# Attention phase: deeper lag between the Tensor and Vector engines, with re-packed PSUM banks

A Trainium2 kernel in raw Bass, reviewed for correctness before it was run.

## The reference

~~~python
import numpy as np
import jax
import jax.numpy as jnp
def _softmax(x, axis=-1):
    return jax.nn.softmax(x, axis=axis)
def _gelu(x):
    return jax.nn.gelu(x, approximate=True)
def _silu(x):
    return jax.nn.silu(x)
def _sigmoid(x):
    return jax.nn.sigmoid(x)
def _layernorm(x, axis=-1, eps=1e-05):
    m = jnp.mean(x, axis=axis, keepdims=True)
    v = jnp.var(x, axis=axis, keepdims=True)
    return (x - m) / jnp.sqrt(v + eps)
def _scatter_add(tgt, idx, src, axis=0):
    return tgt.at[idx].add(src)
def _segment_sum(src, seg, n):
    return jax.ops.segment_sum(src, seg, n)
kernel_name = 'mk_gnn_preln_d2_gnn_r8_45853c'
def setup_inputs(seed: int=0):
    np.random.seed(seed)
    _w = jnp.asarray
    def _rec_inputs():
        import jax
        import jax.numpy as jnp
        _gk = jax.random.key(seed)
        x = -0.0005121 + 1.001 * jax.random.normal(jax.random.fold_in(_gk, 1), (6250, 64), jnp.float32)
        src = jax.random.randint(jax.random.fold_in(_gk, 2), (200000,), 0, 6250, jnp.int32)
        dst = jnp.minimum((6250 * jax.random.uniform(jax.random.fold_in(_gk, 3), (200000,)) ** 2.0).astype(jnp.int32), 49999)
        _o = jnp.argsort(dst, stable=True)
        src = src[_o]
        dst = dst[_o]
        edge_attr_64 = -8.16379e-05 + 0.999858 * jax.random.normal(jax.random.fold_in(_gk, 12), (200000, 64), jnp.float32)
        return (x, src, dst, edge_attr_64)
    x, src, dst, edge_attr_64 = _rec_inputs()
    def _L0_gnn_setup():
        import jax, jax.numpy as jnp
        import numpy as np
        N = 6250
        E = 100000
        DIN = 64
        DEMB = 64
        H = 4
        DH = DEMB // H
        DFFN = DIN
        SLOPE = 0.2
        key = jax.random.key(seed)
        ks = jax.random.split(key, 9)
        s = 0.05
        return {'node_attr': jax.random.normal(ks[0], (N, DIN), jnp.float32), 'edge_index': jax.random.randint(ks[1], (E, 2), 0, N, dtype=jnp.int32), 'Wl': jax.random.normal(ks[2], (DEMB, DIN), jnp.float32) * s, 'Wr': jax.random.normal(ks[3], (DEMB, DIN), jnp.float32) * s, 'att': jax.random.normal(ks[4], (1, H, DH), jnp.float32) * s, 'W1': jax.random.normal(ks[5], (DFFN, DEMB + DIN), jnp.float32) * s, 'b1': jnp.zeros((DFFN,), jnp.float32), 'W2': jax.random.normal(ks[6], (DEMB, DFFN), jnp.float32) * s, 'b2': jnp.zeros((DEMB,), jnp.float32)}
    _L0_gnn_all = _L0_gnn_setup()
    _L0_gnn_in = {k: v for k, v in _L0_gnn_all.items() if k in ('Wl', 'Wr', 'att', 'W1', 'b1', 'W2', 'b2')}
    del _L0_gnn_all
    def _L1_gnn_setup():
        import jax, jax.numpy as jnp
        import numpy as np
        N_NODES = 12500
        N_EDGES = 200000
        EMB = 64
        BN_EPS = 1e-05
        key = jax.random.key(seed)
        ks = jax.random.split(key, 8)
        node_feats = jax.random.normal(ks[0], (N_NODES, EMB), dtype=jnp.float32)
        edge_feats = jax.random.normal(ks[1], (N_EDGES, EMB), dtype=jnp.float32)
        src = jax.random.randint(ks[2], (N_EDGES,), 0, N_NODES, dtype=jnp.int32)
        dst = jax.random.randint(ks[3], (N_EDGES,), 0, N_NODES, dtype=jnp.int32)
        lim1 = 1.0 / np.sqrt(EMB)
        lim2 = 1.0 / np.sqrt(2 * EMB)
        W1 = jax.random.uniform(ks[4], (EMB, 2 * EMB), minval=-lim1, maxval=lim1, dtype=jnp.float32)
        b1 = jax.random.uniform(ks[5], (2 * EMB,), minval=-lim1, maxval=lim1, dtype=jnp.float32)
        W2 = jax.random.uniform(ks[6], (2 * EMB, EMB), minval=-lim2, maxval=lim2, dtype=jnp.float32)
        b2 = jax.random.uniform(ks[7], (EMB,), minval=-lim2, maxval=lim2, dtype=jnp.float32)
        bn_gamma = jnp.ones((EMB,), dtype=jnp.float32)
        bn_beta = jnp.zeros((EMB,), dtype=jnp.float32)
        return {'node_feats': node_feats, 'edge_feats': edge_feats, 'src': src, 'dst': dst, 'W1': W1, 'b1': b1, 'W2': W2, 'b2': b2, 'bn_gamma': bn_gamma, 'bn_beta': bn_beta}
    _L1_gnn_all = _L1_gnn_setup()
    _L1_gnn_in = {k: v for k, v in _L1_gnn_all.items() if k in ('W1', 'b1', 'W2', 'b2', 'bn_gamma', 'bn_beta')}
    del _L1_gnn_all
    return {'x': x, 'src': src, 'dst': dst, 'edge_attr_64': edge_attr_64, 'L0_gnn_Wl': _L0_gnn_in['Wl'], 'L0_gnn_Wr': _L0_gnn_in['Wr'], 'L0_gnn_att': _L0_gnn_in['att'], 'L0_gnn_W1': _L0_gnn_in['W1'], 'L0_gnn_b1': _L0_gnn_in['b1'], 'L0_gnn_W2': _L0_gnn_in['W2'], 'L0_gnn_b2': _L0_gnn_in['b2'], 'L1_gnn_W1': _L1_gnn_in['W1'], 'L1_gnn_b1': _L1_gnn_in['b1'], 'L1_gnn_W2': _L1_gnn_in['W2'], 'L1_gnn_b2': _L1_gnn_in['b2'], 'L1_gnn_bn_gamma': _L1_gnn_in['bn_gamma'], 'L1_gnn_bn_beta': _L1_gnn_in['bn_beta']}
def reference(x, src, dst, edge_attr_64, L0_gnn_Wl, L0_gnn_Wr, L0_gnn_att, L0_gnn_W1, L0_gnn_b1, L0_gnn_W2, L0_gnn_b2, L1_gnn_W1, L1_gnn_b1, L1_gnn_W2, L1_gnn_b2, L1_gnn_bn_gamma, L1_gnn_bn_beta):
    import jax
    import jax.numpy as jnp
    def _L0_gnn_ref(node_attr, edge_index, Wl, Wr, att, W1, b1, W2, b2):
        import jax, jax.numpy as jnp
        import numpy as np
        N = 6250
        E = 100000
        DIN = 64
        DEMB = 64
        H = 4
        DH = DEMB // H
        DFFN = DIN
        SLOPE = 0.2
        ngl = (node_attr @ Wl.T).reshape(N, H, DH)
        ngr = (node_attr @ Wr.T).reshape(N, H, DH)
        idx = jnp.concatenate([edge_index, edge_index[:, ::-1]], axis=0)
        src, dst = (idx[:, 0], idx[:, 1])
        gl = ngl[src]
        gr = ngr[dst]
        score = (att * jax.nn.leaky_relu(gl + gr, SLOPE)).sum(-1)
        m = jax.ops.segment_max(score, src, num_segments=N)
        ex = jnp.exp(score - m[src])
        denom = jax.ops.segment_sum(ex, src, num_segments=N)
        alpha = ex / (denom[src] + 1e-16)
        out = jax.ops.segment_sum(gr * alpha[:, :, None], src, num_segments=N)
        out = out.reshape(N, H * DH)
        h = jnp.concatenate([out, node_attr], axis=1)
        h = jax.nn.gelu(h @ W1.T + b1, approximate=False)
        return h @ W2.T + b2
    def _L1_gnn_ref(node_feats, edge_feats, src, dst, W1, b1, W2, b2, bn_gamma, bn_beta):
        import jax, jax.numpy as jnp
        import numpy as np
        N_NODES = 12500
        N_EDGES = 200000
        EMB = 64
        BN_EPS = 1e-05
        n_nodes = node_feats.shape[0]
        msg = node_feats[src] + edge_feats
        agg = jax.ops.segment_sum(msg, dst, num_segments=n_nodes)
        h = jax.nn.relu(agg @ W1 + b1) @ W2 + b2
        mean = jnp.mean(h, axis=0)
        var = jnp.mean(jnp.square(h - mean), axis=0)
        h = (h - mean) * jax.lax.rsqrt(var + BN_EPS) * bn_gamma + bn_beta
        return h
    edge_index_t = jnp.stack([src, dst], axis=1)
    h = jnp.maximum(_layernorm(x, axis=-1), 0.0)
    x = x + _L0_gnn_ref(h, edge_index_t, L0_gnn_Wl, L0_gnn_Wr, L0_gnn_att, L0_gnn_W1, L0_gnn_b1, L0_gnn_W2, L0_gnn_b2)
    h = jnp.maximum(_layernorm(x, axis=-1), 0.0)
    x = x + _L1_gnn_ref(h, edge_attr_64, src, dst, L1_gnn_W1, L1_gnn_b1, L1_gnn_W2, L1_gnn_b2, L1_gnn_bn_gamma, L1_gnn_bn_beta)
    return x
_drawn_inputs = setup_inputs
def setup_inputs(seed=0):
    import zlib
    import numpy as np
    out = dict(_drawn_inputs(seed))
    spreads = {'L0_gnn_b1': (0.0, 0.1),
     'L0_gnn_b2': (0.0, 0.1),
     'L1_gnn_bn_gamma': (1.0, 0.2),
     'L1_gnn_bn_beta': (0.0, 0.1)}
    factors = {'L0_gnn_Wl': 64.0,
     'L0_gnn_Wr': 2.783,
     'L0_gnn_att': 34.984,
     'L1_gnn_b1': 8.0,
     'L1_gnn_b2': 64.0}
    for name, (base, spread) in spreads.items():
        noise = np.random.default_rng([zlib.crc32(name.encode()), seed]).standard_normal(out[name].shape)
        drawn = base * np.exp(spread * noise) if base else spread * noise
        out[name] = jnp.asarray(drawn.astype(out[name].dtype))
    for name, factor in factors.items():
        out[name] = (out[name] * factor).astype(out[name].dtype)
    return out
~~~

## The kernel before

This version passed the check below.

Parts that the change does not touch are left out, as marked.

~~~python
from contextlib import ExitStack
import numpy as np
import concourse.bass as bass
from concourse import mybir
F32 = mybir.dt.float32
BF16 = mybir.dt.bfloat16
I32 = mybir.dt.int32
ALU = mybir.AluOpType
ACT = mybir.ActivationFunctionType
AX = mybir.AxisListType
P = 128
N, E, D = 6250, 200000, 64
HEADS = 4
DH = D // HEADS
SLOPE = 0.2
LN_EPS = 1e-5
BN_EPS = 1e-5
BLOCKS = -(-N // P)
LAST = N - (BLOCKS - 1) * P
EDGE_TILES = 8
EDGE_GROUP = EDGE_TILES * P
EDGE_GROUPS = -(-E // EDGE_GROUP)
FULL_EDGES = (EDGE_GROUPS - 1) * EDGE_GROUP
TAIL_PARTS = (E - FULL_EDGES) // EDGE_TILES
EDGE_COLS = EDGE_GROUPS * EDGE_TILES
FULL_COLS = EDGE_COLS - EDGE_TILES
GROUP_TILES = 4
GROUP = GROUP_TILES * P
LOG_P, LOG_ROW = 7, 12
ROW = 1 << LOG_ROW
SORT_LOG = LOG_P + LOG_ROW
NODE_BITS = 13
NODE_MASK = (1 << NODE_BITS) - 1
KEY_BIT = 1 << (2 * NODE_BITS + 1)
NO_KEY = float(np.array([KEY_BIT | ((1 << 2 * NODE_BITS) - 1)], np.int32).view(np.float32)[0])
CHUNKS = 13
CHUNK_ROWS = 32
GROUPS = 832
assert GROUPS * GROUP >= 2 * E + BLOCKS * (GROUP - 1) and GROUPS * GROUP <= 1 << SORT_LOG
TILES = GROUPS * GROUP_TILES
CHUNK_GROUPS = GROUPS // CHUNKS
CHUNK_TILES = TILES // CHUNKS
ROW_TILES = CHUNK_TILES // CHUNK_ROWS
SCAN = ROW_TILES * P
STEP_GROUPS = 2
STEP_TILES = STEP_GROUPS * GROUP_TILES
STEP = STEP_TILES * P
STEPS = GROUPS // STEP_GROUPS
CHUNK_STEPS = STEPS // CHUNKS
GATHER_SLOTS = 8
PAD = GATHER_SLOTS * STEP_TILES
SORTED_STEPS = (1 << SORT_LOG) // STEP
FAR = 8192.0
BIG = 1e30
ACCW = DH + 1
SHIFT = 16384
def at_least(eng, sem, value):
    if isinstance(value, int) and value <= 0:
        return
    eng.wait_ge(sem, value)
def load_blocks(eng, tile, dram, sem):
# ... lines 62 to 77 left out
def layernorm_steps(m, chain, dve, x, h, square, s_var, s_std, turn):
    chain.link(nc_reduce(dve, m.mean[:, :], x[:, :, :]))
    chain.link(dve.tensor_scalar(m.mean[:, :], m.mean[:, :], 1.0 / D, None, ALU.mult))
    spread = m.mean[:, :].unsqueeze(2).to_broadcast([P, BLOCKS, D])
    chain.link(dve.tensor_tensor(h[:, :, :], x[:, :, :], spread, ALU.subtract))
    chain.link(dve.tensor_tensor(square[:, :, :], h[:, :, :], h[:, :, :], ALU.mult))
# ... lines 84 to 90 left out
    chain.link(dve.tensor_tensor(m.rstd[:, :], m.rstd[:, :], m.mean[:, :], ALU.mult))
    spread = m.rstd[:, :].unsqueeze(2).to_broadcast([P, BLOCKS, D])
    return dve.scalar_tensor_tensor(h[:, :, :], h[:, :, :], 0.0, spread, ALU.max, ALU.mult)
def nc_reduce(dve, out, in_, op=ALU.add):
    return dve.tensor_reduce(out, in_, AX.X, op)
def build(nc, t, out, stop=None):
    with ExitStack() as whole:
        m = Memory()
        m.nc, m.t, m.out = nc, t, out
        def sb(name, shape, dt, ctx=whole):
            return ctx.enter_context(nc.sbuf_tensor(name, shape, dt))
        def sem(name):
            return whole.enter_context(nc.semaphore(name))
        m.sb, m.sem = sb, sem
        m.bank = [whole.enter_context(nc.psum_tensor(f"bank{i}", [P, 512], F32)) for i in range(8)]
        m.gr_table = nc.dram_tensor("gr_table", (N, D), F32).ap()
        m.h2_table = nc.dram_tensor("h2_table", (N, D), F32).ap()
        m.gr_rows = nc.dram_tensor("gr_rows", (STEPS, P, STEP_TILES * D), F32).ap()
        m.place_rows = nc.dram_tensor("place_rows", (SORTED_STEPS, STEP), BF16).ap()
        m.pen_rows = nc.dram_tensor("pen_rows", (SORTED_STEPS, SCAN), BF16).ap()
        m.h = sb("h_sb", [P, BLOCKS, D], F32)
        m.src = sb("src_sb", [P, EDGE_COLS], I32)
        m.dst = sb("dst_sb", [P, EDGE_COLS], I32)
        m.ident = sb("ident", [P, P], F32)
        m.ident_bf = sb("ident_bf", [P, P], BF16)
# ... lines 116 to 122 left out
        m.w2t = sb("w2t", [D, D], F32)
        m.b2_l0 = sb("b2_l0", [P, D], F32)
        m.w1_l1 = sb("w1_l1", [D, 2 * D], F32)
        m.b1_l1 = sb("b1_l1", [2 * D, 1], F32)
        m.w2_l1 = sb("w2_l1", [2 * D, D], F32)
        m.cols_l1 = sb("cols_l1", [D, 3], F32)
        m.mean = sb("mean", [P, BLOCKS], F32)
        m.var = sb("var", [P, BLOCKS], F32)
        m.rstd = sb("rstd", [P, BLOCKS], F32)
        m.blk_i = sb("blk_i", [1, GROUPS + 2 * STEP_GROUPS], I32)
        m.blk_f = sb("blk_f", [1, GROUPS], F32)
        m.step_of = sb("step_of", [1, EDGE_GROUPS + 1], I32)
        m.first_of = sb("first_of", [1, EDGE_GROUPS], I32)
        m.shift = sb("shift", [1, EDGE_GROUPS], I32)
        m.acc = sb("acc", [P, BLOCKS, HEADS * ACCW], F32)
        layer0, keys_ctx = (whole.enter_context(ExitStack()) for _ in range(2))
        m.gl_parts = sb("gl_parts", [P, BLOCKS, 3 * D], BF16, layer0)
        m.place = sb("place", [P, TILES + PAD], F32, layer0)
        m.row_of = sb("row_of", [P, TILES + PAD], I32, layer0)
        m.keys = [sb("keys0", [P, ROW], F32, keys_ctx), sb("keys1", [P, ROW], F32, keys_ctx)]
        with ExitStack() as ctx:
            prepare(m, ctx)
        if stop == "prepare":
            return m
        with ExitStack() as ctx:
            final = sort(m, ctx)
        if stop == "sort":
            return m
        with ExitStack() as ctx:
            decode(m, ctx, final)
        keys_ctx.close()
        if stop == "decode":
            return m
        with ExitStack() as ctx:
            attention(m, ctx)
        layer0.close()
        if stop == "attention":
            return m
        m.x = sb("x_sb", [P, BLOCKS, D], F32)
        m.agg = sb("agg", [P, BLOCKS, D], F32)
# ... lines 163 to 166 left out
        if stop == "nodes0":
            return m
        with ExitStack() as ctx:
            messages(m, ctx)
        with ExitStack() as ctx:
            message_nodes(m, ctx)
        return m
def prepare(m, ctx):
    nc, t, sb, sem, bank = m.nc, m.t, m.sb, m.sem, m.bank
# ... lines 176 to 185 left out
    counts = sb("counts", [P, BLOCKS], F32, ctx)
    room = sb("room", [P, BLOCKS], I32, ctx)
    room_f = sb("room_f", [P, BLOCKS], F32, ctx)
    ends = sb("ends", [P, BLOCKS], F32, ctx)
    end_col = sb("end_col", [BLOCKS, 1], F32, ctx)
    span = sb("span", [P, 2, EDGE_GROUPS], F32, ctx)
    spans = sb("spans", [P, 2, EDGE_GROUPS], F32, ctx)
    span_i = sb("span_i", [1, 2, EDGE_GROUPS], I32, ctx)
    blocks_f = sb("blocks_f", [1, 2, EDGE_GROUPS], F32, ctx)
    step_f = sb("step_f", [1, EDGE_GROUPS + 1], F32, ctx)
    bias = sb("bias", [P, BLOCKS], F32, ctx)
    iota_group = sb("iota_group", [BLOCKS, GROUPS], F32, ctx)
    past = sb("past", [BLOCKS, GROUPS], F32, ctx)
    ordinal = sb("ordinal", [P, GROUP_TILES], F32, ctx)
    pad_key = sb("pad_key", [P, BLOCKS], I32, ctx)
    unused = sb("unused", [P, BLOCKS, GROUP_TILES], I32, ctx)
    junk, junk_act = (m.keys[1][:, i * ROW // 2:(i + 1) * ROW // 2].bitcast(BF16)[:, 0:2 * EDGE_COLS] for i in range(2))
    s_init = sem("s_init")
# ... lines 204 to 222 left out
    VECTOR_COUNTS = 28
    with nc.Block() as block:
# ... lines 225 to 238 left out
        def _(act):
# ... lines 240 to 254 left out
            for r, (b, n) in enumerate(rounds):
# ... lines 256 to 261 left out
                nc.scalar.copy(gl[:, b:b + n, :], terms[:, :, 0, :])
                nc.scalar.copy(gr[:, b:b + n, :], terms[:, :, 1, :]).then_inc(s_lr, 1)
            act.wait_ge(s_src_f, 1)
            for b in range(VECTOR_COUNTS, BLOCKS):
# ... lines 266 to 415 left out
def sort(m, ctx):
# ... lines 417 to 426 left out
    HALF = ROW // 2
# ... lines 428 to 430 left out
    with nc.Block() as block:
# ... lines 432 to 435 left out
        def _(dve):
            c = Chain(dve, s_chain)
            at = 0
            def one_pass(distance, at, lo=0, n=ROW):
                va, vb = (m.keys[i][:, lo:lo + n].rearrange("p (a two c) -> p two a c", two=2, c=distance)
                          for i in (at, 1 - at))
                dve.tensor_tensor(vb[:, 0], va[:, 0], va[:, 1], ALU.min)
                c.link(dve.tensor_tensor(vb[:, 1], va[:, 0], va[:, 1], ALU.max))
            def one_pass_by_runs(distance, at, run):
                form = "p (a way b two c) -> p way two a b c"
                sizes = dict(way=2, two=2, b=run // (2 * distance), c=distance)
# ... lines 447 to 450 left out
                c.link(last)
            def passes(distances, at, lo, n):
                for i, distance in enumerate(distances):
                    one_pass(distance, (at + i) % 2, lo, n)
# ... lines 455 to 468 left out
            for stage in range(LOG_ROW, SORT_LOG + 1):
# ... lines 470 to 492 left out
                else:
# ... lines 494 to 502 left out
                    at = 1 - at
            m.sorted_in = at
        @block.tensor
        def _(pe):
# ... lines 507 to 516 left out
        def _(act):
            for n in range(turns):
                for k in range(2 * banks):
                    act.wait_ge(s_tr, n * 2 * banks + k + 1)
                    nc.scalar.copy(m.keys[1 - held[n]][:, 512 * k:512 * (k + 1)], bank[k][:, :]).then_inc(s_moved, 1)
    return m.sorted_in
def decode(m, ctx, final):
    nc, sb, sem, bank = m.nc, m.sb, m.sem, m.bank
    keys, spare = m.keys[final], m.keys[1 - final]
    seg = sb("seg", [P, ROW], F32, ctx)
    seg_i = sb("seg_i", [P, ROW], I32, ctx)
    place_r = sb("place_r", [P, ROW], BF16, ctx)
    pen_r = sb("pen_r", [P, ROW], BF16, ctx)
# ... lines 530 to 541 left out
    def tile_view(tile, k):
        return tile[:, 0:TILES].rearrange("p (r j) -> p j r", j=squares)[:, 4 * k:4 * k + 4, :]
    with nc.Block() as block:
        @block.sync
# ... lines 546 to 567 left out
        def _(dve):
            c = Chain(dve, s_chain)
            key = keys[:, :].bitcast(I32)
            c.link(dve.memset(before[:, :], -1.0))
            c.link(dve.tensor_single_scalar(seg_i[:, :], key, NODE_MASK, ALU.bitwise_and))
            c.link(dve.tensor_scalar(pad_f[:, :], seg_i[:, :], float(NODE_MASK), None, ALU.is_equal))
            c.link(dve.tensor_scalar(seg_i[:, :], key, NODE_BITS, NODE_MASK, ALU.logical_shift_right, ALU.bitwise_and))
            dve.scalar_tensor_tensor(seg[:, :], seg_i[:, :], 2.0, pad_f[:, :], ALU.mult, ALU.add).then_inc(s_seg, 1)
# ... lines 576 to 584 left out
            dve.wait_ge(s_pen_r, 1)
            key = key_t[:, :].bitcast(I32)
            pad_t, place = seg_i[:, 0:TILES], spare[:, 0:TILES].bitcast(I32)
            c.link(dve.tensor_single_scalar(pad_t, key, NODE_MASK, ALU.bitwise_and))
            c.link(dve.tensor_scalar(m.row_of[:, 0:TILES], pad_t, float(N - 1), None, ALU.min))
            c.link(dve.tensor_scalar(m.place[:, 0:TILES], pad_t, float(NODE_MASK), FAR, ALU.is_equal, ALU.mult))
            c.link(dve.tensor_scalar(place, key, NODE_BITS, P - 1, ALU.logical_shift_right, ALU.bitwise_and))
            c.link(dve.tensor_tensor(m.place[:, 0:TILES], m.place[:, 0:TILES], place, ALU.add))
            dve.memset(m.place[:, TILES:TILES + PAD], 0.0)
            c.link(dve.memset(m.row_of[:, TILES:TILES + PAD], 0))
def attention(m, ctx):
    nc, sb, sem, bank = m.nc, m.sb, m.sem, m.bank
    U = GATHER_SLOTS
    V = 4
    outer = CHUNK_STEPS // U
    SW = STEP_TILES * D
    PAIRS = STEP_TILES * HEADS
    rows = [sb(f"rows{k}", [P, STEP_TILES, D], F32, ctx) for k in range(U)]
    rows2 = [sb(f"rows_again{k}", [P, STEP_TILES, D], F32, ctx) for k in range(V)]
    stage = [sb(f"stage{k}", [P, STEP_TILES], I32, ctx) for k in range(U)]
    place_b = [sb(f"place_b{k}", [P, STEP], BF16, ctx) for k in range(V)]
    hot_t = [sb(f"hot_t{k}", [P, STEP], BF16, ctx) for k in range(2)]
    hot2 = [sb(f"hot_sum{k}", [P, STEP_TILES, P], F32, ctx) for k in range(2)]
    z = sb("z", [P, STEP_TILES, D], F32, ctx)
    leaky = sb("leaky", [P, STEP_TILES, D], F32, ctx)
    weighed = sb("weighed", [P, STEP_TILES, D], F32, ctx)
    terms = [sb(f"terms{k}", [P, PAIRS, ACCW], F32, ctx) for k in range(2)]
    scores = sb("scores", [P, CHUNK_TILES, HEADS], F32, ctx)
    weights = sb("weights", [P, CHUNK_TILES, HEADS], F32, ctx)
    score_s = sb("score_s", [P, SCAN], F32, ctx)
    pen_s = sb("pen_s", [P, SCAN + 1], BF16, ctx)
    fore = sb("fore", [P, SCAN], F32, ctx)
    top = sb("top", [P, SCAN], F32, ctx)
    edge_cols = sb("edge_cols", [P, 4], F32, ctx)
    init = sb("init", [P, 2], F32, ctx)
    least = sb("least", [1, HEADS, CHUNK_ROWS + 1], F32, ctx)
# ... lines 621 to 636 left out
    s_load = [sem(f"s_load{k}") for k in range(V)]
    s_place = [sem(f"s_place{k}") for k in range(V)]
    s_hot = sem("s_hot")
    s_step = sem("s_step")
    s_z, s_leaky, s_weighed = sem("s_z"), sem("s_leaky"), sem("s_weighed")
    s_score = sem("s_score")
    s_dve_wait = sem("s_dve_wait")
    s_terms = sem("s_terms")
    s_acc = sem("s_acc")
    s_chain = sem("s_att_dve")
    s_pens = sem("s_pens")
# ... lines 648 to 656 left out
    SCAN_LINKS = 24
    HALF = ROW_TILES // 2
    class Part:
        def __init__(self, c):
            known = isinstance(c, int)
            self.c = c
            self.score = not known or c < CHUNKS
            self.sum = not known or c >= 1
    def loop(eng, part, body):
        body(part, part.c * outer, True)
        with eng.Fori(part.c * outer + 1, part.c * outer + outer) as j:
            body(part, j, False)
    def walk(eng, turn):
        for c in range(2):
            turn(Part(c))
        with eng.Fori(2, CHUNKS) as c:
            turn(Part(c))
        turn(Part(CHUNKS))
    def place_loads(j, k):
        return (j * (U // V) + k // V + 1) * 16
    with nc.Block() as block:
        @block.gpsimd
        def _(pool):
            def body(j):
                for k in range(U):
                    q = U * j + k
                    at_least(pool, s_store[k], j * 16)
                    at_least(pool, s_z, q - U + 1)
                    pool.wait_ge(s_staged, q + 1)
                    pool.sem_inc(s_pool, 1)
                    for g in range(STEP_TILES):
                        pool.indirect_dma_start(rows[k][:, g, :], None, m.gr_table[:, :],
                                                bass.IndirectOffsetOnAxis(stage[k][:, g:g + 1], 0)).then_inc(s_gath[k], 16)
            body(0)
            with pool.Fori(1, CHUNKS * outer) as j:
                body(j)
        @block.sync
        def _(sp):
            def load_place(q, slot):
                sp.dma_start(place_b[slot][:, :], m.place_rows[bass.ds(q, 1), :].to_broadcast([P, STEP])
                             ).then_inc(s_place[slot], 16)
            def body(part, j, first):
                for k in range(U):
                    q, r = U * j + k, U * j + k - CHUNK_STEPS
                    if part.sum:
                        at_least(sp, s_terms, r - V + 1)
                        sp.dma_start(rows2[k % V][:, :, :].rearrange("p g f -> p (g f)"),
                                     m.gr_rows[bass.ds(r, 1), :, :].rearrange("q p f -> p (q f)")
                                     ).then_inc(s_load[k % V], 16)
                    if part.score:
                        sp.wait_ge(s_hot, q + 1)
                        load_place(q + V, k % V)
                        sp.wait_ge(s_gath[k], (j + 1) * 16 * STEP_TILES)
                        sp.dma_start(m.gr_rows[bass.ds(q, 1), :, :].rearrange("q p f -> p (q f)"),
                                     rows[k][:, :, :].rearrange("p g f -> p (g f)")).then_inc(s_store[k], 16)
            for q in range(V):
                load_place(q, q)
            def turn(part):
                loop(sp, part, body)
                if part.score:
                    for k in range(U):
                        sp.wait_ge(s_store[k], (part.c * outer + outer) * 16)
                    sp.sem_inc(s_sp, 1)
            walk(sp, turn)
            for q in range(V):
                sp.wait_ge(s_place[q], (STEPS // V + 1) * 16)
        @block.tensor
        def _(pe):
            def left(q, slot):
                blks = [pe.value_load(m.blk_i[0:1, bass.ds(q * STEP_GROUPS + i, 1)], min_val=0, max_val=BLOCKS - 1)
                        for i in range(STEP_GROUPS)]
                pe.wait_ge(s_hot, q + 1)
                at_least(pe, s_z, q - 1)
                for g in range(STEP_TILES):
                    for part in range(3):
                        last = pe.matmul(bank[slot][:, g * D:(g + 1) * D], hot_t[slot][:, g * P:(g + 1) * P],
                                         m.gl_parts[:, bass.ds(blks[g // GROUP_TILES], 1), part * D:(part + 1) * D
                                                    ].rearrange("p b f -> p (b f)"),
                                         start=part == 0, stop=part == 2)
                return last
            def scatter(r, slot):
                pe.wait_ge(s_terms, r + 1)
                at_least(pe, s_acc, STEP_GROUPS * (r - 1))
                for i in range(STEP_GROUPS):
                    for g in range(i * GROUP_TILES, (i + 1) * GROUP_TILES):
                        last = pe.matmul(bank[2 + 2 * slot + i][:, 0:HEADS * ACCW], hot2[slot][:, g, :],
                                         terms[slot][:, g * HEADS:(g + 1) * HEADS, :].rearrange("p h w -> p (h w)"),
                                         start=g % GROUP_TILES == 0, stop=g % GROUP_TILES == GROUP_TILES - 1)
                return last
            def body(part, j, first):
                for k in range(U):
                    q = U * j + k
                    if part.score:
                        last = left(q + 2, k % 2)
                    if part.sum:
                        last = scatter(q - CHUNK_STEPS, k % 2)
                    last.then_inc(s_step, 1)
            def scan(part):
                c = part.c
                pe.wait_ge(s_sorted, c + 1)
                for g in range(ROW_TILES):
                    last = pe.transpose(bank[6 + g // HALF][:, g % HALF * P:(g % HALF + 1) * P], top[:, g * P:(g + 1) * P],
                                        m.ident[:, :])
                last.then_inc(s_scores_ps, 1)
                pe.wait_ge(s_score_s, 2 * (c + 1))
# ... lines 762 to 764 left out
                last.then_inc(s_edge_ps, 1)
                if part.sum:
                    pe.wait_ge(s_again, c)
                    pe.wait_ge(s_inits, c + 1)
                    pe.matmul(bank[7][:, 2:3 + HEADS], m.ones[0:1, :], again[:, :], start=True, stop=True)
                else:
                    pe.wait_ge(s_inits, c + 1)
                for v in range(2):
                    last = pe.transpose(bank[7][:, v:v + 1], inits[0:1, v, :], m.ident[0:1, 0:1])
                last.then_inc(s_inits_ps, 1)
                pe.wait_ge(s_exp, c + 1)
                for g in range(ROW_TILES):
                    last = pe.transpose(bank[6 + g // HALF][:, g % HALF * P:(g % HALF + 1) * P],
                                        score_s[:, g * P:(g + 1) * P], m.ident[:, :])
                last.then_inc(s_back_ps, 1)
            for q in range(2):
                left(q, q).then_inc(s_step, 1)
            def turn(part):
                loop(pe, part, body)
                if part.score:
                    scan(part)
            walk(pe, turn)
        def half_of_weights(i):
            return (weights[:, :, :].rearrange("p (r g) h -> p g h r", g=ROW_TILES)[:, i * HALF:(i + 1) * HALF],
                    bank[6 + i][:, :].rearrange("p (g h r) -> p g h r", g=HALF, h=HEADS))
        @block.scalar
        def _(act):
# ... lines 792 to 796 left out
            def turn(part):
                c = part.c
                if not part.score:
                    return
                act.wait_ge(s_score, (c + 1) * CHUNK_STEPS)
                nc.scalar.copy(top[:, :].rearrange("p (g h r) -> p g h r", g=ROW_TILES, h=HEADS),
                               scores[:, :, :].rearrange("p (r g) h -> p g h r", g=ROW_TILES)
                               ).then_inc(s_sorted, 1)
                act.wait_ge(s_scores_ps, c + 1)
                nc.scalar.copy(score_s[:, 0:HALF * P], bank[6][:, :]).then_inc(s_score_s, 1)
                if part.sum:
                    act.wait_ge(s_again_arg, c)
                    nc.scalar.activation(again[:, 0:HEADS], again[:, 0:HEADS], ACT.Exp).then_inc(s_again, 1)
                act.wait_ge(s_arg, c + 1)
                nc.scalar.activation(score_s[:, :], score_s[:, :], ACT.Exp).then_inc(s_exp, 1)
                if not isinstance(c, int) or c + 1 < CHUNKS:
                    load_pens(c + 1)
                act.wait_ge(s_back_ps, c + 1)
# ... lines 815 to 819 left out
        def _(dve):
            chain = Chain(dve, s_chain)
            att = m.att[:, :].unsqueeze(1).to_broadcast([P, STEP_TILES, D])
            places = m.iota_row[:, :].unsqueeze(1).to_broadcast([P, STEP_TILES, P])
            def hot_of(q, slot, place_slot, loads):
                dve.wait_ge(s_place[place_slot], loads)
                dve.tensor_scalar(hot_t[slot][:, :], place_b[place_slot][:, :], m.iota_node[:, 0:1], None, ALU.is_equal
                                  ).then_inc(s_hot, 1)
            def stage_of(k, q):
                return dve.tensor_scalar(stage[k][:, :], m.row_of[:, bass.ds(q * STEP_TILES, STEP_TILES)], 0.0, None,
                                         ALU.add)
            def accumulate(r, slot, i):
                blk = dve.value_load(m.blk_i[0:1, bass.ds(r * STEP_GROUPS + i, 1)], min_val=0, max_val=BLOCKS - 1)
                sums = m.acc[:, bass.ds(blk, 1), :].rearrange("p b w -> p (b w)")
                at_least(dve, s_acc, STEP_GROUPS * r + i)
                dve.tensor_tensor(sums, sums, bank[2 + 2 * slot + i][:, 0:HEADS * ACCW], ALU.add).then_inc(s_acc, 1)
            def body(part, j, first):
                for k in range(U):
                    q, r = U * j + k, U * j + k - CHUNK_STEPS
                    add = part.sum and not (first and k < 2)
                    tile = q * STEP_TILES - part.c * CHUNK_TILES
                    if not isinstance(tile, int):
                        tile = nc.s_assert_within(tile, 0, CHUNK_TILES - STEP_TILES, skip_runtime_bounds_check_because=
                                                  "a chunk's steps are its tiles")
                    dve.wait_ge(s_step, q + 1)
                    if part.score:
                        dve.wait_ge(s_gath[k], (j + 1) * 16 * STEP_TILES)
                        dve.tensor_tensor(z[:, :, :], bank[k % 2][:, 0:SW].rearrange("p (g f) -> p g f", f=D),
                                          rows[k][:, :, :], ALU.add).then_inc(s_z, 1)
                        hot_of(q + 2, k % 2, (k + 2) % V, place_loads(j, k + 2))
                        dve.wait_ge(s_z, q + 1)
                        dve.scalar_tensor_tensor(leaky[:, :, :], z[:, :, :], SLOPE, z[:, :, :], ALU.mult,
                                                 ALU.max).then_inc(s_leaky, 1)
                    if part.sum:
                        at = m.place[:, bass.ds(r * STEP_TILES, STEP_TILES)].unsqueeze(2).to_broadcast([P, STEP_TILES, P])
                        dve.tensor_tensor(hot2[k % 2][:, :, :], places, at, ALU.is_equal)
                        weight = weights[:, bass.ds(tile, STEP_TILES), :].rearrange("p g h -> p (g h)")
                        dve.wait_ge(s_load[k % V], place_loads(j - outer, k))
                        dve.tensor_tensor(terms[k % 2][:, :, 0:DH],
                                          rows2[k % V][:, :, :].rearrange("p g (h f) -> p (g h) f", f=DH),
                                          weight.unsqueeze(2).to_broadcast([P, PAIRS, DH]), ALU.mult)
                        dve.tensor_copy(terms[k % 2][:, :, DH:ACCW], weight.unsqueeze(2)).then_inc(s_terms, 1)
                    if part.score:
                        dve.wait_ge(s_leaky, q + 1)
                        dve.tensor_tensor(weighed[:, :, :], leaky[:, :, :], att, ALU.mult).then_inc(s_weighed, 1)
                        at_least(dve, s_gath[(k - 1) % U], (j + (k > 0)) * 16 * STEP_TILES)
                        stage_of((k - 1) % U, q + U - 1).then_inc(s_staged, 1)
                    if add:
                        accumulate(r - 2, k % 2, 0)
                    if part.score:
                        dve.wait_ge(s_weighed, q + 1)
                        dve.sem_inc(s_dve_wait, 1)
                        nc_reduce(dve, scores[:, bass.ds(tile, STEP_TILES), :].rearrange("p g h -> p (g h)"),
                                  weighed[:, :, :].rearrange("p g (h f) -> p (g h) f", f=DH)).then_inc(s_score, 1)
                    if add:
                        accumulate(r - 2, k % 2, 1)
            def scan(part):
                c = part.c
                down = slice(None, None, -1)
                dve.wait_ge(s_pens, (c + 1) * 16 * HEADS)
                dve.tensor_copy(edge_cols[:, 0:1], pen_s[:, 0:1])
                nc_reduce(dve, edge_cols[:, 1:2], pen_s[:, 1:SCAN], ALU.min)
                dve.wait_ge(s_scores_ps, c + 1)
                dve.tensor_copy(score_s[:, HALF * P:], bank[7][:, :]).then_inc(s_score_s, 1)
                dve.wait_ge(s_score_s, 2 * (c + 1))
# ... lines 885 to 889 left out
                edges = bank[6][0:1, :].rearrange("p (v h r) -> p v h r", v=4, h=HEADS)
                first, others, last_fore, first_back = (edges[:, v] for v in range(4))
                dve.wait_ge(s_edge_ps, c + 1)
                chain.link(dve.tensor_copy(ahead[:, :, 1:], first))
                chain.link(dve.tensor_tensor(least[:, :, 1:], ahead[:, :, 1:], others, ALU.min))
                chain.link(dve.tensor_copy(latest[:, :, 1:], last_fore))
                chain.link(dve.tensor_tensor(link[:, :, 0:CHUNK_ROWS - 1], ahead[:, :, 2:], others[:, :, 0:CHUNK_ROWS - 1],
                                             ALU.add))
                chain.link(dve.tensor_copy(inits[:, 1, :].rearrange("p (h r) -> p h r", h=HEADS)[:, :, 0:CHUNK_ROWS - 1],
                                           ahead[:, :, 2:]))
                chain.link(dve.tensor_scalar(same[:, :], ahead[:, :, 1], 0.0, None, ALU.is_equal))
                chain.link(dve.tensor_tensor_scan(ahead[:, :, :].rearrange("p h r -> p (h r)"),
                                                  least[:, :, :].rearrange("p h r -> p (h r)"),
                                                  latest[:, :, :].rearrange("p h r -> p (h r)"), -BIG, ALU.add, ALU.max))
                chain.link(dve.tensor_tensor_scan(back[:, :, :].rearrange("p h r -> p (h r)")[:, down],
                                                  link[:, :, :].rearrange("p h r -> p (h r)")[:, down],
                                                  bank[6][0:1, 3 * P:4 * P][:, down], -BIG, ALU.add, ALU.max))
                if part.sum:
                    chain.link(dve.tensor_tensor(newer[:, :], latest[:, :, 0], back[:, :, 0], ALU.max))
                    chain.link(dve.tensor_tensor(newer[:, :], latest[:, :, 0], newer[:, :], ALU.subtract))
# ... lines 910 to 916 left out
                chain.link(dve.tensor_copy(init[:, :], bank[7][:, 0:2]))
                if part.sum:
                    chain.link(dve.tensor_copy(again_all[:, :], bank[7][:, 2:3 + HEADS]))
                chain.link(dve.tensor_tensor_scan(fore[:, :], pen_s[:, 0:SCAN], score_s[:, :], init[:, 0:1], ALU.add, ALU.max))
# ... lines 921 to 923 left out
                dve.tensor_tensor(score_s[:, :], score_s[:, :], top[:, :], ALU.subtract).then_inc(s_arg, 1)
                if part.sum:
                    blk = dve.value_load(m.blk_i[0:1, bass.ds(c * CHUNK_GROUPS, 1)], min_val=0, max_val=BLOCKS - 1)
                    chain.link(dve.tensor_scalar(is_node[:, :], m.iota_node[:, 0:1], again_all[:, HEADS:HEADS + 1], None,
                                                 ALU.is_equal))
                    chain.link(dve.tensor_scalar(factor[:, :], again_all[:, 0:HEADS], -1.0, is_node[:, 0:1], ALU.add,
                                                 ALU.mult))
                    chain.link(dve.tensor_scalar(factor[:, :], factor[:, :], 1.0, None, ALU.add))
                    sums = m.acc[:, bass.ds(blk, 1), :].rearrange("p b (h w) -> p (b h) w", w=ACCW)
                    chain.link(dve.tensor_tensor(sums, sums, factor[:, :].unsqueeze(2).to_broadcast([P, HEADS, ACCW]),
                                                 ALU.mult))
                dve.wait_ge(s_back_ps, c + 1)
# ... lines 936 to 938 left out
                dve.wait_ge(s_weights_act, c + 1)
            for k in range(U - 1):
                stage_of(k, k).then_inc(s_staged, 1)
            chain.link(dve.memset(m.acc[:, :, :], 0.0))
            dve.memset(pen_s[:, SCAN:SCAN + 1], 0.0)
            dve.memset(least[:, :, :], -BIG)
            dve.memset(latest[:, :, :], -BIG)
            dve.memset(link[:, :, :], -BIG)
            chain.link(dve.memset(inits[:, :, :], -BIG))
            for q in range(2):
                hot_of(q, q, q, 16)
            def turn(part):
                c = part.c
                loop(dve, part, body)
                if part.sum:
                    for i in range(2):
                        dve.wait_ge(s_step, c * CHUNK_STEPS + CHUNK_STEPS + i + 1)
                        for g in range(STEP_GROUPS):
                            accumulate((c - 1) * CHUNK_STEPS + CHUNK_STEPS - 2 + i, i, g)
                    dve.wait_ge(s_acc, c * CHUNK_GROUPS)
                if part.score:
                    before = chain.n
                    if not isinstance(c, int):
                        chain.turns = (c - 2) * SCAN_LINKS
                    scan(part)
                    if part.sum:
                        assert chain.n - before == SCAN_LINKS, chain.n - before
            walk(dve, turn)
# ... lines 967 to 1077 left out
def messages(m, ctx):
    nc, sb, sem, bank = m.nc, m.sb, m.sem, m.bank
    attrs = m.t["edge_attr_64"]
    U = 4
# ... lines 1082 to 1104 left out
    with nc.Block() as block:
# ... lines 1106 to 1133 left out
        def _(pe):
            def body(i):
                for k in range(U):
# ... lines 1137 to 1143 left out
                    with pe.If_lt(pe.to_reg(before), pe.to_reg(end)), pe.Fori(before, end) as r:
                        pe.wait_ge(s_hot, r + 1)
                        for e in range(EDGE_TILES):
                            last = pe.matmul(bank[2][:, 0:D], hot_more[:, e, :], rows[k][:, e, :], start=e == 0,
# ... lines 1148 to 1151 left out
        def _(dve):
            def stage_of(k, g):
                return dve.tensor_scalar(stage[k][:, :], m.src[:, bass.ds(g * EDGE_TILES, EDGE_TILES)], 0.0, None, ALU.add)
            def hot_of(out, g, blk):
                to = m.dst_f[:, bass.ds(g * EDGE_TILES, EDGE_TILES)].unsqueeze(2).to_broadcast([P, EDGE_TILES, P])
                return dve.tensor_tensor(out[:, :, :], m.nodes[:, bass.ds(blk * P, P)].unsqueeze(1).to_broadcast(
                    [P, EDGE_TILES, P]), to, ALU.is_equal)
            def add_first(g, k, steps):
# ... lines 1160 to 1162 left out
                dve.wait_ge(s_first_ps, g + 1)
                dve.tensor_tensor(sums, sums, bank[k][:, 0:D], ALU.add).then_inc(s_agg, 1)
            def body(i):
                for k in range(U):
# ... lines 1167 to 1181 left out
                    with dve.If_lt(dve.to_reg(before), dve.to_reg(end)), dve.Fori(before, end) as r:
                        blk = nc.s_assert_within(r + moved - SHIFT, 0, BLOCKS - 1, skip_runtime_bounds_check_because=
                                                 "the steps of a group are blocks of its dst")
                        hot_of(hot_more, g, blk).then_inc(s_hot, 1)
                        at_least(dve, s_agg, r + g)
                        dve.wait_ge(s_sum_ps, r + 1)
                        sums = m.agg[:, bass.ds(blk, 1), :].rearrange("p b f -> p (b f)")
                        dve.tensor_tensor(sums, sums, bank[2][:, 0:D], ALU.add).then_inc(s_agg, 1)
                    dve.engine_nop().then_inc(s_done, 1)
            for k in range(U - 1):
# ... lines 1192 to 1312 left out
_INS = ['x', 'src', 'dst', 'edge_attr_64', 'L0_gnn_Wl', 'L0_gnn_Wr', 'L0_gnn_att', 'L0_gnn_W1', 'L0_gnn_b1',
        'L0_gnn_W2', 'L0_gnn_b2', 'L1_gnn_W1', 'L1_gnn_b1', 'L1_gnn_W2', 'L1_gnn_b2', 'L1_gnn_bn_gamma',
        'L1_gnn_bn_beta']
def kernel(**inputs):
# ... lines 1317 to 1320 left out
    for name in _INS:
        a = np.ascontiguousarray(inputs[name])
        arrays[f"in_{name}"] = a
        t[name] = nc.dram_tensor(f"in_{name}", a.shape, mybir.dt.from_np(a.dtype), kind="ExternalInput").ap()
    out = nc.dram_tensor("out_0", (N, D), F32, kind="ExternalOutput").ap()
# ... lines 1326 to 1329 left out
~~~

## The change

The attention phase lets the Tensor engine run four steps ahead of the Vector engine instead of two, so that neither waits for the other at each step. A constant `LAG = 4` sets the number of slots of `hot_t`, `hot2`, `terms` and the score banks. The scatter sums are packed four to a bank through `sums_of`, which frees two more banks for the gathered left rows. Place rows are loaded six steps ahead through the same four buffers, and waits, drains and the tail of `blk_i` are sized from `LAG`.

~~~diff
--- before.py
+++ after.py
@@ -47,8 +47,9 @@
 STEP = STEP_TILES * P
 STEPS = GROUPS // STEP_GROUPS
 CHUNK_STEPS = STEPS // CHUNKS
 GATHER_SLOTS = 8
+LAG = 4
 PAD = GATHER_SLOTS * STEP_TILES
 SORTED_STEPS = (1 << SORT_LOG) // STEP
 FAR = 8192.0
 BIG = 1e30
@@ -128,9 +129,9 @@
         m.cols_l1 = sb("cols_l1", [D, 3], F32)
         m.mean = sb("mean", [P, BLOCKS], F32)
         m.var = sb("var", [P, BLOCKS], F32)
         m.rstd = sb("rstd", [P, BLOCKS], F32)
-        m.blk_i = sb("blk_i", [1, GROUPS + 2 * STEP_GROUPS], I32)
+        m.blk_i = sb("blk_i", [1, GROUPS + LAG * STEP_GROUPS], I32)
         m.blk_f = sb("blk_f", [1, GROUPS], F32)
         m.step_of = sb("step_of", [1, EDGE_GROUPS + 1], I32)
         m.first_of = sb("first_of", [1, EDGE_GROUPS], I32)
         m.shift = sb("shift", [1, EDGE_GROUPS], I32)
@@ -602,14 +603,14 @@
     rows = [sb(f"rows{k}", [P, STEP_TILES, D], F32, ctx) for k in range(U)]
     rows2 = [sb(f"rows_again{k}", [P, STEP_TILES, D], F32, ctx) for k in range(V)]
     stage = [sb(f"stage{k}", [P, STEP_TILES], I32, ctx) for k in range(U)]
     place_b = [sb(f"place_b{k}", [P, STEP], BF16, ctx) for k in range(V)]
-    hot_t = [sb(f"hot_t{k}", [P, STEP], BF16, ctx) for k in range(2)]
-    hot2 = [sb(f"hot_sum{k}", [P, STEP_TILES, P], F32, ctx) for k in range(2)]
+    hot_t = [sb(f"hot_t{k}", [P, STEP], BF16, ctx) for k in range(LAG)]
+    hot2 = [sb(f"hot_sum{k}", [P, STEP_TILES, P], F32, ctx) for k in range(LAG)]
     z = sb("z", [P, STEP_TILES, D], F32, ctx)
     leaky = sb("leaky", [P, STEP_TILES, D], F32, ctx)
     weighed = sb("weighed", [P, STEP_TILES, D], F32, ctx)
-    terms = [sb(f"terms{k}", [P, PAIRS, ACCW], F32, ctx) for k in range(2)]
+    terms = [sb(f"terms{k}", [P, PAIRS, ACCW], F32, ctx) for k in range(LAG)]
     scores = sb("scores", [P, CHUNK_TILES, HEADS], F32, ctx)
     weights = sb("weights", [P, CHUNK_TILES, HEADS], F32, ctx)
     score_s = sb("score_s", [P, SCAN], F32, ctx)
     pen_s = sb("pen_s", [P, SCAN + 1], BF16, ctx)
@@ -671,8 +672,11 @@
             turn(Part(c))
         with eng.Fori(2, CHUNKS) as c:
             turn(Part(c))
         turn(Part(CHUNKS))
+    def sums_of(slot, i):
+        at = (slot % 2 * STEP_GROUPS + i) * HEADS * ACCW
+        return bank[4 + slot // 2][:, at:at + HEADS * ACCW]
     def place_loads(j, k):
         return (j * (U // V) + k // V + 1) * 16
     with nc.Block() as block:
         @block.gpsimd
@@ -692,8 +696,9 @@
                 body(j)
         @block.sync
         def _(sp):
             def load_place(q, slot):
+                at_least(sp, s_hot, q - V + 1)
                 sp.dma_start(place_b[slot][:, :], m.place_rows[bass.ds(q, 1), :].to_broadcast([P, STEP])
                              ).then_inc(s_place[slot], 16)
             def body(part, j, first):
                 for k in range(U):
@@ -703,31 +708,30 @@
                         sp.dma_start(rows2[k % V][:, :, :].rearrange("p g f -> p (g f)"),
                                      m.gr_rows[bass.ds(r, 1), :, :].rearrange("q p f -> p (q f)")
                                      ).then_inc(s_load[k % V], 16)
                     if part.score:
-                        sp.wait_ge(s_hot, q + 1)
-                        load_place(q + V, k % V)
+                        load_place(q + LAG + 2, (k + LAG + 2) % V)
                         sp.wait_ge(s_gath[k], (j + 1) * 16 * STEP_TILES)
                         sp.dma_start(m.gr_rows[bass.ds(q, 1), :, :].rearrange("q p f -> p (q f)"),
                                      rows[k][:, :, :].rearrange("p g f -> p (g f)")).then_inc(s_store[k], 16)
-            for q in range(V):
-                load_place(q, q)
+            for q in range(LAG + 2):
+                load_place(q, q % V)
             def turn(part):
                 loop(sp, part, body)
                 if part.score:
                     for k in range(U):
                         sp.wait_ge(s_store[k], (part.c * outer + outer) * 16)
                     sp.sem_inc(s_sp, 1)
             walk(sp, turn)
-            for q in range(V):
-                sp.wait_ge(s_place[q], (STEPS // V + 1) * 16)
+            for q in range(STEPS + LAG + 2 - V, STEPS + LAG + 2):
+                sp.wait_ge(s_place[q % V], (q // V + 1) * 16)
         @block.tensor
         def _(pe):
             def left(q, slot):
                 blks = [pe.value_load(m.blk_i[0:1, bass.ds(q * STEP_GROUPS + i, 1)], min_val=0, max_val=BLOCKS - 1)
                         for i in range(STEP_GROUPS)]
                 pe.wait_ge(s_hot, q + 1)
-                at_least(pe, s_z, q - 1)
+                at_least(pe, s_z, q - LAG + 1)
                 for g in range(STEP_TILES):
                     for part in range(3):
                         last = pe.matmul(bank[slot][:, g * D:(g + 1) * D], hot_t[slot][:, g * P:(g + 1) * P],
                                          m.gl_parts[:, bass.ds(blks[g // GROUP_TILES], 1), part * D:(part + 1) * D
@@ -735,22 +739,22 @@
                                          start=part == 0, stop=part == 2)
                 return last
             def scatter(r, slot):
                 pe.wait_ge(s_terms, r + 1)
-                at_least(pe, s_acc, STEP_GROUPS * (r - 1))
+                at_least(pe, s_acc, STEP_GROUPS * (r - LAG + 1))
                 for i in range(STEP_GROUPS):
                     for g in range(i * GROUP_TILES, (i + 1) * GROUP_TILES):
-                        last = pe.matmul(bank[2 + 2 * slot + i][:, 0:HEADS * ACCW], hot2[slot][:, g, :],
+                        last = pe.matmul(sums_of(slot, i), hot2[slot][:, g, :],
                                          terms[slot][:, g * HEADS:(g + 1) * HEADS, :].rearrange("p h w -> p (h w)"),
                                          start=g % GROUP_TILES == 0, stop=g % GROUP_TILES == GROUP_TILES - 1)
                 return last
             def body(part, j, first):
                 for k in range(U):
                     q = U * j + k
                     if part.score:
-                        last = left(q + 2, k % 2)
+                        last = left(q + LAG, k % LAG)
                     if part.sum:
-                        last = scatter(q - CHUNK_STEPS, k % 2)
+                        last = scatter(q - CHUNK_STEPS, k % LAG)
                     last.then_inc(s_step, 1)
             def scan(part):
                 c = part.c
                 pe.wait_ge(s_sorted, c + 1)
@@ -776,9 +780,9 @@
                 for g in range(ROW_TILES):
                     last = pe.transpose(bank[6 + g // HALF][:, g % HALF * P:(g % HALF + 1) * P],
                                         score_s[:, g * P:(g + 1) * P], m.ident[:, :])
                 last.then_inc(s_back_ps, 1)
-            for q in range(2):
+            for q in range(LAG):
                 left(q, q).then_inc(s_step, 1)
             def turn(part):
                 loop(pe, part, body)
                 if part.score:
@@ -831,49 +835,49 @@
             def accumulate(r, slot, i):
                 blk = dve.value_load(m.blk_i[0:1, bass.ds(r * STEP_GROUPS + i, 1)], min_val=0, max_val=BLOCKS - 1)
                 sums = m.acc[:, bass.ds(blk, 1), :].rearrange("p b w -> p (b w)")
                 at_least(dve, s_acc, STEP_GROUPS * r + i)
-                dve.tensor_tensor(sums, sums, bank[2 + 2 * slot + i][:, 0:HEADS * ACCW], ALU.add).then_inc(s_acc, 1)
+                dve.tensor_tensor(sums, sums, sums_of(slot, i), ALU.add).then_inc(s_acc, 1)
             def body(part, j, first):
                 for k in range(U):
                     q, r = U * j + k, U * j + k - CHUNK_STEPS
-                    add = part.sum and not (first and k < 2)
+                    add = part.sum and not (first and k < LAG)
                     tile = q * STEP_TILES - part.c * CHUNK_TILES
                     if not isinstance(tile, int):
                         tile = nc.s_assert_within(tile, 0, CHUNK_TILES - STEP_TILES, skip_runtime_bounds_check_because=
                                                   "a chunk's steps are its tiles")
                     dve.wait_ge(s_step, q + 1)
                     if part.score:
                         dve.wait_ge(s_gath[k], (j + 1) * 16 * STEP_TILES)
-                        dve.tensor_tensor(z[:, :, :], bank[k % 2][:, 0:SW].rearrange("p (g f) -> p g f", f=D),
+                        dve.tensor_tensor(z[:, :, :], bank[k % LAG][:, 0:SW].rearrange("p (g f) -> p g f", f=D),
                                           rows[k][:, :, :], ALU.add).then_inc(s_z, 1)
-                        hot_of(q + 2, k % 2, (k + 2) % V, place_loads(j, k + 2))
+                        hot_of(q + LAG, k % LAG, (k + LAG) % V, place_loads(j, k + LAG))
                         dve.wait_ge(s_z, q + 1)
                         dve.scalar_tensor_tensor(leaky[:, :, :], z[:, :, :], SLOPE, z[:, :, :], ALU.mult,
                                                  ALU.max).then_inc(s_leaky, 1)
                     if part.sum:
                         at = m.place[:, bass.ds(r * STEP_TILES, STEP_TILES)].unsqueeze(2).to_broadcast([P, STEP_TILES, P])
-                        dve.tensor_tensor(hot2[k % 2][:, :, :], places, at, ALU.is_equal)
+                        dve.tensor_tensor(hot2[k % LAG][:, :, :], places, at, ALU.is_equal)
                         weight = weights[:, bass.ds(tile, STEP_TILES), :].rearrange("p g h -> p (g h)")
                         dve.wait_ge(s_load[k % V], place_loads(j - outer, k))
-                        dve.tensor_tensor(terms[k % 2][:, :, 0:DH],
+                        dve.tensor_tensor(terms[k % LAG][:, :, 0:DH],
                                           rows2[k % V][:, :, :].rearrange("p g (h f) -> p (g h) f", f=DH),
                                           weight.unsqueeze(2).to_broadcast([P, PAIRS, DH]), ALU.mult)
-                        dve.tensor_copy(terms[k % 2][:, :, DH:ACCW], weight.unsqueeze(2)).then_inc(s_terms, 1)
+                        dve.tensor_copy(terms[k % LAG][:, :, DH:ACCW], weight.unsqueeze(2)).then_inc(s_terms, 1)
                     if part.score:
                         dve.wait_ge(s_leaky, q + 1)
                         dve.tensor_tensor(weighed[:, :, :], leaky[:, :, :], att, ALU.mult).then_inc(s_weighed, 1)
                         at_least(dve, s_gath[(k - 1) % U], (j + (k > 0)) * 16 * STEP_TILES)
                         stage_of((k - 1) % U, q + U - 1).then_inc(s_staged, 1)
                     if add:
-                        accumulate(r - 2, k % 2, 0)
+                        accumulate(r - LAG, k % LAG, 0)
                     if part.score:
                         dve.wait_ge(s_weighed, q + 1)
                         dve.sem_inc(s_dve_wait, 1)
                         nc_reduce(dve, scores[:, bass.ds(tile, STEP_TILES), :].rearrange("p g h -> p (g h)"),
                                   weighed[:, :, :].rearrange("p g (h f) -> p (g h) f", f=DH)).then_inc(s_score, 1)
                     if add:
-                        accumulate(r - 2, k % 2, 1)
+                        accumulate(r - LAG, k % LAG, 1)
             def scan(part):
                 c = part.c
                 down = slice(None, None, -1)
                 dve.wait_ge(s_pens, (c + 1) * 16 * HEADS)
@@ -944,18 +948,18 @@
             dve.memset(least[:, :, :], -BIG)
             dve.memset(latest[:, :, :], -BIG)
             dve.memset(link[:, :, :], -BIG)
             chain.link(dve.memset(inits[:, :, :], -BIG))
-            for q in range(2):
-                hot_of(q, q, q, 16)
+            for q in range(LAG):
+                hot_of(q, q, q % V, (q // V + 1) * 16)
             def turn(part):
                 c = part.c
                 loop(dve, part, body)
                 if part.sum:
-                    for i in range(2):
+                    for i in range(LAG):
                         dve.wait_ge(s_step, c * CHUNK_STEPS + CHUNK_STEPS + i + 1)
                         for g in range(STEP_GROUPS):
-                            accumulate((c - 1) * CHUNK_STEPS + CHUNK_STEPS - 2 + i, i, g)
+                            accumulate((c - 1) * CHUNK_STEPS + CHUNK_STEPS - LAG + i, i, g)
                     dve.wait_ge(s_acc, c * CHUNK_GROUPS)
                 if part.score:
                     before = chain.n
                     if not isinstance(c, int):
~~~

## The check

The check is the build for the chip, then a run in the instruction-level simulator with its race detector on. The run must end, and the outputs must be finite and agree with the reference within bounds. The ways it can end:

A. it passes
B. a data race: two accesses to the same memory (SBUF, PSUM or DRAM) that nothing orders, a PSUM bank conflict among them
C. a semaphore race: a wait that different increments can meet, or an increment or clear that is not ordered with a wait and can change what the wait sees
D. deadlock or hang: instructions wait on each other for ever, whether the build finds the cycle, the simulator stops, or the run times out
E. NaN or inf turns up in an output or on the way
F. wrong values: finite, but they differ from the reference by more than the check allows
G. a read of memory that was never written or still holds another tile's data, or an access out of bounds
H. the build refuses the kernel: no space, an operand or instruction that the hardware rules do not allow, or a check of the builder such as low-precision accumulation
I. the chip stops the program with an error

## The review, before the run

With these constants there are 416 steps, 32 per chunk, with U = 8, V = 4 and LAG = 4.

**Step semaphore.** The Tensor engine gives four increments for `left(0..3)`. Body q then brings `s_step` to q + 5. The Vector engine's `dve.wait_ge(s_step, q + 1)` therefore covers `left(q)` and `scatter(r - 4)`. This closes the reuse of `hot_t[k % LAG]`, `hot2[k % LAG]` and `terms[k % LAG]`.

**Score banks 0 to 3.** `left(q + 4)` waits for `s_z >= q + 1`, which is the read of the same bank by step q. This is safe.

**Place rows.** `load_place(q)` waits for `s_hot >= q - 3`, which is the read of the previous contents of its slot. `place_loads(j, k + 4)` equals (2j + (k + 4)//4 + 1) * 16, the right load count. The prologue loads 4 and 5 need only `hot_of(0)` and `hot_of(1)`, so there is no cycle. The last row loaded is 421 of 512. The final waits on loads 418 to 421 match the number issued.

**End of a chunk.** The wait `c * CHUNK_STEPS + CHUNK_STEPS + i + 1` is the increment of body 32c + 28 + i. That body ran `scatter(32(c-1) + 28 + i)` in slot i. The accumulate indices and the `s_acc` totals agree, and `first and k < LAG` skips exactly those four.

**Bounds and space.** `left(419)` reads `blk_i` entry 839 of 840. The code that fills the tail is not shown, and the wider tail must be written too. Attention grows by about 16 KiB per partition. A rough sum gives about 193 KB, below 208 KiB. Only the 16 extra bytes of `blk_i` touch decode.

**Numerics.** Each scatter group issues its four matmuls together, and groups in one bank follow one another on the in-order engine. A later `start` clears written-bits but not finished data. `left` already packs eight groups into a bank in this way.

**Scatter banks: least trust.** Before, each slot and half had its own bank, `bank[2 + 2 * slot + i]`. Now `sums_of` puts slots 0 and 1 in bank 4 and slots 2 and 3 in bank 5, at columns 0, 68, 136 and 204. The bytes are disjoint, but the waits still work by slot.

Take q = 37, r = 5:
- The Vector engine runs `accumulate(1, 1, ...)` and reads `bank[4][:, 136:272]`. Its wait, `s_step >= 38`, covers only `scatter(1)`.
- The Tensor engine may be in body 36, where `scatter(4, 0)` writes `bank[4][:, 0:136]`. That needs `s_terms >= 5` and `s_acc >= 2`. Both are met by the end of Vector step 36.
- No wait orders `scatter(4)` against `accumulate(1)`. The `s_place`, `s_load` and `s_gath` waits do not come from the Tensor engine.

The even case is open too: `scatter(1)` in slot 1 is unordered with `accumulate(0)` in slot 0 at q = 36.

The Trainium skill's PSUM page says a Tensor write and a Vector read of one bank and quadrant collide even at disjoint columns, and that guards must go by bank. These outputs cover all 128 partitions, so no quadrant keeps them apart. In scoring steps several Vector instructions usually separate the two accesses. In the last chunk only `hot2` and `terms` do, while eight fp32 matmuls run, so a real overlap is plausible. A detector that goes by ordering needs no overlap.

The existing scan code gives the Scalar and Vector engines separate banks (6 and 7), which fits a rule kept by bank. The new packing breaks that rule. The main way to pass would be a detector that looks only at bytes, or a schedule that never overlaps.

Chances: A 0.27, B 0.60, C 0.02, D 0.03, E 0.01, F 0.02, G 0.03, H 0.02, I 0.00.

Forecast: B

## The result

The version failed with a data race.

~~~text
PsumBankConflict: PSUM bank conflict (core 0): DVE READ(bank4) and the earlier PE WRITE(bank4) both use PSUM bank 4, partitions 0-31, and nothing orders them: the earlier instruction is PE instruction #1537 and engine DVE is only synchronized with PE instructions through #1505. Two engines may not access one 2048-byte PSUM bank within the same 32-partition quadrant at the same time, reads included and whether or not their bytes overlap (here partitions 0-127 on PE and 0-127 on DVE): the bank is one single-ported RAM per partition and the hardware does not arbitrate. On trn2 the NEFF runs to completion and NRT reports TRAINIUM_NC_ERROR_TYPE_PSUM_COLLISION (NRT_EXEC_COMPLETED_WITH_ERR, code 1004), a colliding read can return corrupted data and a colliding Activation or DVE write is mostly dropped; measured for every pairing of a PE write, an Activation read or write and a DVE read or write in one block, clean across quadrants and across banks. Order the two with a semaphore wait, or put them on different banks. (neuron-cc's scheduler fences such pairs, in a pass concourse does not run; Tile serializes the accesses to each PSUM bank.)
Prior Instruction I-5828 :  PE Matmult out=[dt.float32@bank4_set+204:[[512, 128], [1, 68]]] in=[dt.float32@terms1_set+476:[[544, 128], [1, 68]], dt.float32@hot_sum1_set+896:[[1024, 128], [1, 128]]] start_tensor_calc=False stop_tensor_calc=True tile_size=(128, 128) tile_position=(0, 0)  update:S[s_step]++1
Current Instruction I-9930 : DVE TensorTensor out=[dt.float32@acc_set:R[DVE_tmp_9935][[3332, 128], [1, 68]]] in=[dt.float32@acc_set:R[DVE_tmp_9935][[3332, 128], [1, 68]], dt.float32@bank4_set:[[512, 128], [1, 68]]] op=AluOpType.add  update:S[s_acc]++1
~~~

## The repair

A later version passed the same check. Against the failing version:

~~~diff
--- before.py
+++ after.py
@@ -42,19 +42,19 @@
 CHUNK_TILES = TILES // CHUNKS
 ROW_TILES = CHUNK_TILES // CHUNK_ROWS
 SCAN = ROW_TILES * P
 STEP_GROUPS = 2
 STEP_TILES = STEP_GROUPS * GROUP_TILES
 STEP = STEP_TILES * P
 STEPS = GROUPS // STEP_GROUPS
 CHUNK_STEPS = STEPS // CHUNKS
 GATHER_SLOTS = 8
-LAG = 4
+LAG = 2
 PAD = GATHER_SLOTS * STEP_TILES
 SORTED_STEPS = (1 << SORT_LOG) // STEP
 FAR = 8192.0
 BIG = 1e30
 ACCW = DH + 1
 SHIFT = 16384
 def at_least(eng, sem, value):
     if isinstance(value, int) and value <= 0:
         return
@@ -668,20 +668,19 @@
         with eng.Fori(part.c * outer + 1, part.c * outer + outer) as j:
             body(part, j, False)
     def walk(eng, turn):
         for c in range(2):
             turn(Part(c))
         with eng.Fori(2, CHUNKS) as c:
             turn(Part(c))
         turn(Part(CHUNKS))
     def sums_of(slot, i):
-        at = (slot % 2 * STEP_GROUPS + i) * HEADS * ACCW
-        return bank[4 + slot // 2][:, at:at + HEADS * ACCW]
+        return bank[4 + slot][:, i * HEADS * ACCW:(i + 1) * HEADS * ACCW]
     def place_loads(j, k):
         return (j * (U // V) + k // V + 1) * 16
     with nc.Block() as block:
         @block.gpsimd
         def _(pool):
             def body(j):
                 for k in range(U):
                     q = U * j + k
                     at_least(pool, s_store[k], j * 16)
~~~

## Which parts matter

Each of these was run through the same check:

- only the part of the repair at lines 51 to 51 (from `LAG = 4`) of the failing version: failed with a data race, as before
- only the part of the repair at lines 677 to 678 (from `at = (slot % 2 * STEP_GROUPS + i) * HEADS * ACCW`) of the failing version: failed with a data race, as before

## Why

**The fault.** The new `sums_of` computes `at = (slot % 2 * STEP_GROUPS + i) * HEADS * ACCW` and returns columns of `bank[4 + slot // 2]`. With `HEADS * ACCW` = 68, slots 0 and 1 share bank 4 at columns 0, 68, 136 and 204, and slots 2 and 3 share bank 5. Before the change, each slot and half had its own bank, `bank[2 + 2 * slot + i]`. The bytes stay disjoint, but two steps now use one bank, and the waits are still set for one slot, so they leave some accesses of its neighbour in the bank unordered.

**What the message names.**
- The PE write goes to `bank4_set+204` from `terms1` and `hot_sum1_set+896`. That is slot 1, i = 1, g = 7 (896 = 7 * 128), the last matmul of a `scatter` in slot 1.
- The DVE read takes 68 columns from the start of bank 4. That is `accumulate` in slot 0, i = 0.

**The order of events.** Take the first such pair, q = 36 and r = 4, where DVE runs `accumulate(0, 0, 0)`.
1. Its wait is `s_step >= 37`. Four increments come from the prologue and 33 from bodies 0 to 32, so it covers `scatter(0)` and nothing later.
2. PE may already have run body 33, which ends with `scatter(1, 1)`. That needs `s_terms >= 2`, met by DVE step 33. Its `s_acc` bound, 2 * (1 - 3), is negative.
3. No DVE wait covers body 33, so the read of bank 4 and the write to bank 4 are unordered.

The gap from #1505 to #1537 is 32. One scoring body with both parts issues 24 matmuls in `left` and 8 in `scatter`, so the gap fits one body if only matmuls are numbered. The message does not print the trip. Other slot-0 accumulates, including the one in the end-of-chunk drain, have the same shape.

**The repair.** It needs both parts.
- `LAG = 2` alone failed with a data race. Slots 0 and 1 still map to bank 4, because `slot // 2` is 0 for both. `accumulate(r - 2)` is again unordered with `scatter(r - 1)`.
- The new `sums_of` alone failed with a data race. With four slots, `bank[4 + slot]` reaches banks 6 and 7, which `scan` uses. By the code, the last `s_score` increment of chunk 1 comes before the drain. It can release the Scalar copy and then the PE transposes into banks 6 and 7, while the drain still has to read slots 2 and 3 there. The message of that run is not printed, so this pair is derived, not shown.

With both parts, slot 0 uses bank 4, slot 1 uses bank 5, and no slot reaches banks 6 and 7, which the scan uses. `scatter(r)` waits for `s_acc >= 2 * (r - 1)`, so both halves of step r - 2, the last user of its bank, have been read. `accumulate` waits on `s_step` for the whole scatter that it reads. Every scatter write and accumulate read of banks 4 and 5 is ordered both ways, so this is a cure and not a silencing. It gives up the run-ahead of four steps.

The place-row schedule, the final `s_place` waits and the size of `blk_i` have nothing to do with the fault. They still follow `LAG`, and the repair leaves their lines as they are.

**Why four slots do not fit.** With a bank for each slot, four score banks, four scatter banks and two scan banks make ten, and there are eight. A separate lag of 4 for `left` and 2 for the scatter would fit the bank count (not run).

**Not settled.** The trip of the message, and whether the two accesses overlap in time, are not shown.

## On a chip

It can do harm on a chip: the Trainium skill's PSUM page says that a TensorE write and a VectorE read of one bank and quadrant at the same time raise `PSUM_COLLISION` even at disjoint columns, end the run with status 1004 and can corrupt the read. The harm needs a real overlap in time, and nothing shown tells whether this schedule produces one.

## The review in hindsight

The review named the cause and the right letter. The deciding step was to go from bytes to banks: "The bytes are disjoint, but the waits still work by slot." It then counted `s_step`, `s_terms` and `s_acc` with real numbers. Its second example, "`scatter(1)` in slot 1 is unordered with `accumulate(0)` in slot 0 at q = 36", has exactly the shape of the tool's pair.

One supporting remark is too broad: "The existing scan code gives the Scalar and Vector engines separate banks (6 and 7)". That holds for the copies into `score_s` at the start of the scan. Later the Vector engine also reads bank 6 through `edges = bank[6][0:1, :]`, after a wait on `s_edge_ps`. The old scatter mapping, one bank per slot and half, was the stronger evidence that the kernel kept banks apart.

The review ranked its doubts correctly. It closed the place-row loads, the end-of-chunk indices and the reuse of `hot_t`, `hot2` and `terms`, and none of these shows up in the failure.

## What to carry to other kernels

When a change packs several slots into one PSUM bank, check the order of every two engines by bank and 32-partition quadrant, not by column range: a wait that guards one slot need not order its neighbour in the bank. When a pipeline gets deeper, count the banks first, including those of phases that run between its loops. Here either half of the repair alone still failed: by the code, one left two slots in one bank and the other let four slots spread into banks 6 and 7, which the scan uses.
